# Repacking the sorted-value and running-sum table: interleaved ranks, four rows per pair, narrower rows, five tables, new masks and index arithmetic

A Trainium2 kernel in Tile, reviewed for correctness before it was run.

## The reference

~~~python
import numpy as np
import jax
import jax.numpy as jnp
def _softmax(x, axis=-1):
    return jax.nn.softmax(x, axis=axis)
def _gelu(x):
    return jax.nn.gelu(x, approximate=True)
def _silu(x):
    return jax.nn.silu(x)
def _sigmoid(x):
    return jax.nn.sigmoid(x)
def _layernorm(x, axis=-1, eps=1e-5):
    m = jnp.mean(x, axis=axis, keepdims=True)
    v = jnp.var(x, axis=axis, keepdims=True)
    return (x - m) / jnp.sqrt(v + eps)
def _scatter_add(tgt, idx, src, axis=0):
    return tgt.at[idx].add(src)
def _segment_sum(src, seg, n):
    return jax.ops.segment_sum(src, seg, n)
kernel_name = 'mk_adj_preln_d2_adj_1024_4aee23'
def setup_inputs(seed: int = 0):
    np.random.seed(seed)
    _w = jnp.asarray
    def _rec_inputs():
        import jax
        import jax.numpy as jnp
        _gk = jax.random.key(seed)
        x = -0.0003929 + 0.9999 * jax.random.normal(jax.random.fold_in(_gk, 1), (32, 512, 1024), jnp.float32)
        _a = jax.random.bernoulli(jax.random.fold_in(_gk, 2), 0.015625, (512, 512))
        _a = jnp.logical_or(_a, jnp.swapaxes(_a, -1, -2))
        _a = jnp.logical_or(_a, jnp.eye(512, dtype=bool))
        _af = _a.astype(jnp.float32)
        _af = _af * jax.random.uniform(jax.random.fold_in(_gk, 3), (512, 512), jnp.float32, 0.05, 0.198159)
        adj = _af
        return x, adj
    x, adj = _rec_inputs()
    def _L0_gnn_setup():
        import jax, jax.numpy as jnp
        import numpy as np
        NEG_SLOPE = 0.01
        key = jax.random.key(seed)
        k1, k2, k3, k4, k5 = jax.random.split(key, 5)
        B, C, N, O = (32, 512, 1024, 512)
        x = jax.random.normal(k1, (B, C, N), dtype=jnp.float32)
        wq = jax.random.normal(k2, (C,), dtype=jnp.float32) * (1.0 / np.sqrt(C))
        wk = jax.random.normal(k3, (C,), dtype=jnp.float32) * (1.0 / np.sqrt(C))
        wm = jax.random.normal(k4, (O, C), dtype=jnp.float32) * (1.0 / np.sqrt(C))
        bm = jax.random.normal(k5, (O,), dtype=jnp.float32) * 0.01
        return {'x': x, 'wq': wq, 'wk': wk, 'wm': wm, 'bm': bm}
    _L0_gnn_all = _L0_gnn_setup()
    _L0_gnn_in = {k: v for k, v in _L0_gnn_all.items() if k in ('wq', 'wk', 'bm', )}
    del _L0_gnn_all
    def _L1_gnn_setup():
        import jax, jax.numpy as jnp
        import numpy as np
        DIM = 199
        K_HOP = 3
        def _khop_support(n, k):
            A = np.eye(n, dtype=np.float64)
            idx = np.arange(n)
            A[idx, (idx + 1) % n] = 1.0
            A[(idx + 1) % n, idx] = 1.0
            S = np.linalg.matrix_power(A, k)
            return (S > 0).astype(np.float32)
        key = jax.random.key(seed)
        kx, kk = jax.random.split(key)
        batch, n, f = (256, DIM, 1024)
        x = jax.random.normal(kx, (batch, n, f), dtype=jnp.float32)
        support = jnp.asarray(_khop_support(n, K_HOP))
        limit = float(np.sqrt(6.0 / (n + n)))
        kernel = jax.random.uniform(kk, (n, n), minval=-limit, maxval=limit, dtype=jnp.float32)
        bias = jnp.zeros((f,), dtype=jnp.float32)
        return {'x': x, 'support': support, 'kernel': kernel, 'bias': bias}
    _L1_gnn_all = _L1_gnn_setup()
    _L1_gnn_in = {k: v for k, v in _L1_gnn_all.items() if k in ('bias', )}
    del _L1_gnn_all
    return {
        "x": x,
        "adj": adj,
        "L0_gnn_wq": _L0_gnn_in["wq"],
        "L0_gnn_wk": _L0_gnn_in["wk"],
        "L0_gnn_bm": _L0_gnn_in["bm"],
        "L1_gnn_bias": _L1_gnn_in["bias"],
    }
def reference(x, adj, L0_gnn_wq, L0_gnn_wk, L0_gnn_bm, L1_gnn_bias):
    import jax
    import jax.numpy as jnp
    def _L0_gnn_ref(x, wq, wk, wm, bm):
        import jax, jax.numpy as jnp
        import numpy as np
        NEG_SLOPE = 0.01
        q = jnp.einsum('c,bcn->bn', wq, x)
        k = jnp.einsum('c,bcn->bn', wk, x)
        scores = q[:, None, :] + k[:, :, None]
        scores = jnp.where(scores > 0, scores, NEG_SLOPE * scores)
        att = jax.nn.softmax(scores, axis=-1)
        agg = jnp.einsum('bcn,bmn->bcm', x, att)
        out = jnp.einsum('oc,bcm->bom', wm, agg) + bm[None, :, None]
        return jax.nn.relu(out)
    def _L1_gnn_ref(x, support, kernel, bias):
        import jax, jax.numpy as jnp
        import numpy as np
        DIM = 199
        K_HOP = 3
        def _khop_support(n, k):
            A = np.eye(n, dtype=np.float64)
            idx = np.arange(n)
            A[idx, (idx + 1) % n] = 1.0
            A[(idx + 1) % n, idx] = 1.0
            S = np.linalg.matrix_power(A, k)
            return (S > 0).astype(np.float32)
        W = support * kernel
        out = jnp.einsum('bnf,nm->bmf', x, W)
        out = out + bias
        return out
    h = jnp.maximum(_layernorm(x, axis=-1), 0.0)
    x = x + _L0_gnn_ref(h, L0_gnn_wq, L0_gnn_wk, adj, L0_gnn_bm)
    h = jnp.maximum(_layernorm(x, axis=-1), 0.0)
    x = x + _L1_gnn_ref(h, adj, adj, L1_gnn_bias)
    return x
~~~

## The kernel before

This version passed the check below.

~~~python
from contextlib import ExitStack
import concourse.bass as bass
import concourse.tile as tile
from concourse import mybir
from concourse.bass import ts
from concourse.masks import make_identity, make_lower_triangular, make_upper_triangular
from concourse._compat import with_exitstack
F32 = mybir.dt.float32
U8 = mybir.dt.uint8
U32 = mybir.dt.uint32
AF = mybir.ActivationFunctionType
ALU = mybir.AluOpType
AX = mybir.AxisListType
P = 128
HALF = 512
SLOPE = 0.01
EPS = 1e-5
DATA = 126
PAIRS = 63
QUAD = 32
ROUND = 12582912.0
FAR = -1.0e30
TABLES = 6
ROWS = 18
QROWS = 4
PLAN = {
    "adjacency": (-108.2,),
    "biases": (103.637,),
    "columns": (-0.644,),
    "combine": (
        295.175, 296.981, 297.681, 298.56, 293.456, 294.898, 296.312, 299.441, 298.758,
        299.991, 297.356, 298.478, 299.289, 299.451, 296.18, 297.782,
    ),
    "compare_mask": (-39.924,),
    "divide": (279.776,),
    "excess": (274.084,),
    "factors": (31.052,),
    "fetch": (71.51,),
    "finish": (356.071, 361.635, 372.571, 377.123, 391.802, 417.732, 398.837, 420.531),
    "from_rows": (87.236,),
    "gather": (260.35, 264.453, 263.071, 264.447, 267.501, 263.458, 263.983, 262.344),
    "holes": (-60, -50, -40, -30, -20, -10),
    "later": (82.669,),
    "lift": (343.707, 352.288, 361.264, 350.629),
    "load0": (-132.547,),
    "load1": (-83.561,),
    "load2": (-110.642,),
    "load3": (-58.45,),
    "lower": (25.135, 20.956, 15.44, 19.087, 14.733, 13.756, 46.166, 37.237),
    "masks": (-18.987,),
    "norm0": (-31.509,),
    "norm1": (326.35,),
    "pads": (-73.925, -73.9, -73.8, -73.7, -73.6, -73.5),
    "propagate": (346.423, 349.207, 352.169, 365.765, 371.233, 382.761, 381.981, 389.706),
    "rank": (17.984, 18.872, 20.129, 19.992, 25.594, 25.16, 26.367, 26.318),
    "reload0": (283.236,),
    "reload1": (289.947,),
    "reload2": (275.592,),
    "reload3": (294.126,),
    "relu0": (-21.389, -21.25, -20.652, -20.617),
    "relu1": (336.308, 336.463, 336.836, 338.53),
    "row": (1.149,),
    "scan": (88.672, 94.082, 102.974, 119.344, 135.342, 151.67, 171.394, 183.726, 197.836),
    "scatter": (49.236, 49.927, 49.759, 49.383, 53.226, 50.436, 50.301, 52.611),
    "scores": (-2.312,),
    "slopes0": (-23.106,),
    "slopes1": (327.104,),
    "spread": (10.418, 15.798, 4.081, 13.981, 26.765, 25.953, 18.654, 18.733),
    "square": (58.25,),
    "stationary": (82.87, 113.617, 158.362),
    "stats0": (-66.042, -57.278, -62.987, -37.25),
    "stats1": (317.836, 318.803, 321.449, 320.562),
    "sums": (90.354, 96.928, 115.433, 127.043, 139.894, 157.148, 175.982, 190.223, 211.407),
    "to_rows": (21.507, 28.041),
    "totals": (87.7,),
    "turn0": (305.575, 305.673, 305.631, 305.894),
    "turn1": (311.888, 311.406, 311.889, 311.693),
    "turn_adjacency": (-56.308,),
    "value": (4.654, 14.383, -2.141, 4.319, 19.868, 19.769, 15.801, 17.456),
    "weigh": (288.834, 288.645, 287.955, 288.582, 291.515, 291.657, 292.795, 290.433),
    "weights": (79.137,),
}
FIRST = {
    "columns": ((-42.337, 0), (-5.231, 0), (-2.394, 0), (1.4, 0), (-0.267, 0)),
    "combine": (
        (1.654, -0.5293), (1.005, -0.3379), (12.151, -0.5389), (4.662, 1.8664), (-2.717, -0.8902),
    ),
    "divide": ((-6.522, 0), (2.121, 0), (-5.673, 0), (4.125, 0), (-1.132, 0)),
    "excess": ((-1.018, 0), (2.997, 0), (-2.579, 0), (2.459, 0), (2.332, 0)),
    "factors": ((12.008, 0), (36.085, 0), (20.556, 0), (-17.001, 0), (38.59, 0)),
    "fetch": ((-13.827, 0), (-9.161, 0), (-4.562, 0), (-10.853, 0), (-1.955, 0)),
    "finish": (
        (-7.71, -0.5057), (2.749, -0.1853), (2.024, 0.1345), (-9.528, -0.7581), (-1.467, 0.1212),
    ),
    "from_rows": ((-16.545, 0), (143.901, 0), (-18.52, 0), (2.567, 0), (44.362, 0)),
    "gather": (
        (-9.577, -0.9485), (-11.32, -0.6577), (-4.449, 0.1722), (-9.629, -0.1251), (0.796, 0.0714),
    ),
    "later": ((-7.518, 0), (-7.347, 0), (-5.042, 0), (-3.972, 0), (4.883, 0)),
    "lift": (
        (18.493, -0.0414), (7.449, -0.8273), (15.021, 1.1896), (12.507, -0.3341), (13.391, 1.5716),
    ),
    "load0": ((-55.083, 0), (-28.454, 0), (-82.787, 0), (-89.755, 0), (-8.172, 0)),
    "load1": ((-101.05, 0), (-75.105, 0), (-63.613, 0), (-51.655, 0), (-0.85, 0)),
    "load2": ((-75.638, 0), (-49.315, 0), (-74.213, 0), (-72.717, 0), (-4.898, 0)),
    "load3": ((-124.613, 0), (-99.018, 0), (-53.784, 0), (-32.124, 0), (2.903, 0)),
    "lower": (
        (-42.973, -0.9302), (-15.708, -0.6946), (-9.312, -0.2971), (10.582, -0.0696), (34.856, -0.2988),
    ),
    "norm0": ((-83.601, 0), (-72.105, 0), (-7.68, 0), (-14.053, 0), (-0.379, 0)),
    "norm1": ((7.168, 0), (3.555, 0), (4, 0), (0.017, 0), (-5.5, 0)),
    "propagate": (
        (2.872, -0.6898), (4.018, -0.2375), (-1.06, -0.345), (-1.214, -0.2813), (-1.309, -0.0657),
    ),
    "rank": (
        (-28.589, 0.7379), (-2.87, -0.0721), (-9.055, 1.3394), (2.403, 0.1874), (-13.459, 0.0458),
    ),
    "reload0": ((-6.546, 0), (6.572, 0), (3.271, 0), (5.826, 0), (-6.189, 0)),
    "reload1": ((-1.43, 0), (8.813, 0), (6.594, 0), (3.913, 0), (-1.301, 0)),
    "reload2": ((-12.374, 0), (4.019, 0), (-0.514, 0), (8.006, 0), (-11.757, 0)),
    "reload3": ((1.756, 0), (10.208, 0), (8.663, 0), (2.721, 0), (1.743, 0)),
    "relu0": (
        (-45.821, -0.4234), (-30.012, 0.2683), (5.354, 1.299), (-1.745, 0.0153), (3.565, -0.5324),
    ),
    "relu1": (
        (9.188, 0.8499), (2.193, -0.013), (10.49, -0.8921), (-4.148, -0.0533), (5.006, -0.1977),
    ),
    "row": ((-24.758, 0), (-11.86, 0), (-11.402, 0), (-3.047, 0), (-12.236, 0)),
    "scan": (
        (-10.549, -0.0092), (-6.067, 0.0274), (-9.758, -0.1074), (-3.442, 0.0619), (-0.102, -0.002),
    ),
    "scatter": (
        (-17.315, 0.2618), (-11.153, 0.1679), (0.523, -0.1955), (-0.018, 0.156), (10.696, 0.3981),
    ),
    "scores": ((-62.327, 0), (-16.533, 0), (-8.214, 0), (-8.615, 0), (-9.042, 0)),
    "slopes0": ((-60.963, 0), (-35.582, 0), (0.527, 0), (-21.398, 0), (0.491, 0)),
    "slopes1": ((7.724, 0), (5.221, 0), (19.376, 0), (1.394, 0), (7.329, 0)),
    "spread": (
        (-20.028, 0.1376), (-6.015, 0.992), (8.718, 0.232), (10.947, -0.0528), (-1.297, 0.1468),
    ),
    "stationary": (
        (-9.533, -0.0517), (-0.489, 0.0893), (-5.756, -0.1735), (-6.449, -0.1248), (4.497, -0.0251),
    ),
    "stats0": (
        (-104.674, 0.702), (-77.356, 0.023), (-31.203, 0.8527), (-27.97, 0.4148), (-4.885, 0.5116),
    ),
    "stats1": (
        (1.142, 1.1308), (0.139, -0.1099), (5.326, 1.0258), (1.699, -0.7252), (-0.894, -0.2163),
    ),
    "sums": (
        (-8.312, -0.031), (-5.309, 0.0498), (-7.225, -0.0992), (-0.666, 0.0426), (1.428, -0.0107),
    ),
    "to_rows": (
        (-22.19, 0.5865), (-4.005, -0.1384), (-1.537, -0.1666), (6.658, -0.9288), (6.396, -0.6681),
    ),
    "totals": ((-8.637, 0), (-5.524, 0), (-8.905, 0), (-5.244, 0), (1.382, 0)),
    "turn0": ((-0.966, 0.9178), (2.05, 1.1944), (5.507, -0.2416), (13.541, 1.3559), (6.422, 0.711)),
    "turn1": (
        (-5.235, 2.5311), (3.046, 0.3048), (6.19, 0.6659), (-2.074, -0.6081), (-2.371, 1.8837),
    ),
    "value": (
        (-38.477, -0.2052), (-18.574, 0.6364), (-1.298, 0.5607), (-3.097, 0.6813), (-5.339, -0.0078),
    ),
    "weigh": (
        (-11.307, 0.6182), (-3.966, -0.0933), (3.637, 0.3643), (2.741, 0.6417), (-2.168, 0.2103),
    ),
    "weights": ((-7.839, 0), (-5.68, 0), (-3.274, 0), (-1.31, 0), (1.823, 0)),
}
LAST = {
    "columns": ((7.408, 0), (2.218, 0), (11.624, 0), (6.617, 0), (9.298, 0)),
    "combine": (
        (184.23, -0.647), (7.018, -0.6426), (4.54, 0.7582), (4.732, 1.7176), (6.572, -0.8403),
    ),
    "divide": ((175.719, 0), (2.439, 0), (-3.673, 0), (2.742, 0), (4.328, 0)),
    "excess": ((172.709, 0), (3.234, 0), (1.536, 0), (-5.245, 0), (8.713, 0)),
    "factors": ((-5.036, 0), (-12.606, 0), (17.188, 0), (-12.641, 0), (7.562, 0)),
    "fetch": ((5.667, 0), (1.995, 0), (5.156, 0), (-1.217, 0), (1.341, 0)),
    "finish": (
        (752.974, -0.831), (173.796, 0.1634), (35.432, 0.5906), (9.597, -0.1536), (9.066, 0.2434),
    ),
    "from_rows": ((25.9, 0), (-8.653, 0), (58.217, 0), (-28.261, 0), (43.051, 0)),
    "gather": (
        (101.051, 0.216), (-8.639, -0.072), (-5.087, 1.1752), (-14.123, 0.4665), (-2.602, 0.5368),
    ),
    "later": ((0.737, 0), (-1.136, 0), (1.467, 0), (-1.907, 0), (0.849, 0)),
    "lift": (
        (672.474, -0.1486), (148.041, 0.9567), (2.069, -0.3739), (-5.116, -0.8497), (9.866, -0.3635),
    ),
    "load0": ((12.482, 0), (-10.446, 0), (10.113, 0), (26.477, 0), (12.881, 0)),
    "load1": ((8.565, 0), (-2.916, 0), (7.683, 0), (3.901, 0), (9.225, 0)),
    "load2": ((10.73, 0), (-7.079, 0), (9.026, 0), (16.382, 0), (11.246, 0)),
    "load3": ((6.556, 0), (0.944, 0), (6.437, 0), (-7.671, 0), (7.352, 0)),
    "lower": ((7.891, 0.7606), (5.91, 0.0675), (6.632, -0.3221), (4.185, 0.085), (-8.584, -0.9119)),
    "norm0": ((5.676, 0), (-5.611, 0), (-9.183, 0), (7.298, 0), (0.139, 0)),
    "norm1": ((475.687, 0), (28.063, 0), (6.859, 0), (-1.332, 0), (5.794, 0)),
    "propagate": (
        (596.703, -0.8376), (163.809, 0.449), (19.838, 0.2381), (11.729, 0.2555), (5.899, 0.3903),
    ),
    "rank": (
        (-2.589, 0.6928), (5.461, -0.1937), (0.02, -0.026), (5.847, -0.6285), (-7.144, 0.4027),
    ),
    "reload0": ((186.975, 0), (19.309, 0), (2.616, 0), (-11.068, 0), (1.934, 0)),
    "reload1": ((188.475, 0), (13.938, 0), (8.204, 0), (-5.46, 0), (2.61, 0)),
    "reload2": ((185.266, 0), (25.427, 0), (-3.749, 0), (-17.456, 0), (1.164, 0)),
    "reload3": ((189.41, 0), (10.593, 0), (11.683, 0), (-1.968, 0), (3.031, 0)),
    "relu0": (
        (2.963, -0.0256), (7.12, -0.1679), (8.766, 1.0619), (3.154, -0.8416), (4.866, 2.1596),
    ),
    "relu1": (
        (604.604, 1.7958), (83.629, -0.2152), (11.877, -0.0534), (8.108, -0.7588), (0.579, -0.3608),
    ),
    "row": ((1.346, 0), (1.769, 0), (-4.698, 0), (5.976, 0), (3.349, 0)),
    "scan": (
        (17.801, 0.0161), (-0.943, -0.0277), (1.636, 0.0044), (0.232, 0.0257), (-2.014, -0.0307),
    ),
    "scatter": (
        (5.727, 2.006), (13.436, -0.8758), (-5.468, 2.101), (12.252, -0.4746), (2.744, -0.5779),
    ),
    "scores": ((0.747, 0), (-5.983, 0), (-2.76, 0), (-7.479, 0), (1.955, 0)),
    "slopes0": ((1.024, 0), (2.908, 0), (5.071, 0), (-1.07, 0), (4.948, 0)),
    "slopes1": ((539.731, 0), (58.386, 0), (15.551, 0), (7.223, 0), (6.638, 0)),
    "spread": (
        (7.301, 0.6589), (2.012, -0.1657), (9.697, 0.4379), (7.069, 0.8337), (-3.111, -0.3359),
    ),
    "stationary": (
        (16.724, -0.0169), (3.862, -0.0642), (5.161, -0.0228), (-3.22, -0.0684), (3.518, -0.0444),
    ),
    "stats0": (
        (-5.453, 0.7925), (-17.491, 0.7637), (-12.573, 0.3999), (-14.769, 1.0323), (-13.319, 0.2235),
    ),
    "stats1": (
        (354.084, 1.0639), (9.906, 1.4353), (2.659, 2.2622), (-2.153, -0.4059), (4.657, 0.7732),
    ),
    "sums": ((18.395, 0.0128), (2.363, 0.0252), (3.849, 0.0387), (2.74, 0.0204), (-0.152, 0.0061)),
    "to_rows": (
        (-0.331, 0.1776), (12.054, 0.2426), (14.784, -0.3194), (7.069, -0.8968), (5.378, -0.2223),
    ),
    "totals": ((3.844, 0), (3.459, 0), (-1.478, 0), (1.95, 0), (0.924, 0)),
    "turn0": (
        (265.555, 1.0963), (7.801, -0.9435), (3.039, -0.4779), (3.47, 0.1534), (-0.462, 1.4708),
    ),
    "turn1": (
        (216.713, -0.6256), (3.701, 0.5607), (-0.76, 0.1936), (-0.017, 3.0742), (4.039, 0.0933),
    ),
    "value": (
        (4.347, 0.188), (-0.222, 0.3806), (-0.583, -0.0893), (-2.438, -0.1695), (-3.999, -0.4413),
    ),
    "weigh": (
        (173.986, 1.8669), (11.094, 0.0333), (0.843, -0.3579), (-1.317, 0.3478), (7.763, -0.8627),
    ),
    "weights": ((4.082, 0), (-4.041, 0), (3.658, 0), (-6.152, 0), (-0.666, 0)),
}
DONE = mybir.DependencyInfo(mybir.DependencyClass.Sync, mybir.DependencyReason.DATA)
@with_exitstack
def kernel_body(
    ctx: ExitStack,
    tc: tile.TileContext,
    x: bass.AP,
    adj: bass.AP,
    wq: bass.AP,
    wk: bass.AP,
    bm: bass.AP,
    bias: bass.AP,
    out: bass.AP,
):
    nc = tc.nc
    B, C, N = x.shape
    NC = C // P
    NN = N // P
    NH = N // HALF
    NB = N // DATA + 1
    NQ = N * QUAD // P
    W = C + 16
    HP = P // 2
    const = ctx.enter_context(tc.tile_pool(name="const", bufs=1))
    xp = ctx.enter_context(tc.tile_pool(name="xp", bufs=ROWS))
    vp = ctx.enter_context(tc.tile_pool(name="vp", bufs=8))
    vsp = ctx.enter_context(tc.tile_pool(name="vsp", bufs=5))
    tp = ctx.enter_context(tc.tile_pool(name="tp", bufs=2))
    gp = ctx.enter_context(tc.tile_pool(name="gp", bufs=1))
    wp = ctx.enter_context(tc.tile_pool(name="wp", bufs=1))
    sp = ctx.enter_context(tc.tile_pool(name="sp", bufs=2))
    dr = ctx.enter_context(tc.tile_pool(name="dr", bufs=1, space=bass.MemoryType.DRAM))
    ps = ctx.enter_context(tc.tile_pool(name="ps", bufs=8, space=bass.MemoryType.PSUM))
    def sorted_rows(td, h, n):
        rows = td.rearrange("(h p k) w -> p h k w", p=P, k=3)
        return rows[:, h : h + n, 2, :]
    ident = const.tile([P, P], F32, name="ident")
    make_identity(nc, ident)
    wqk = const.tile([P, NC, QUAD], F32, name="wqk")
    nc.vector.memset(wqk, 0.0)
    nc.scalar.dma_start(wqk[:, :, 0], wq.rearrange("(c p) -> p c", p=P))
    nc.scalar.dma_start(wqk[:, :, 1], wk.rearrange("(c p) -> p c", p=P))
    eps_sb = const.tile([P, 1], F32, name="eps_sb")
    nc.vector.memset(eps_sb, EPS)
    nc.scalar.preload_act_table_set("natural_log_exp_and_others")
    bm_sb = const.tile([P, NC], F32, name="bm_sb")
    nc.scalar.dma_start(bm_sb, bm.rearrange("(c p) -> p c", p=P))
    nbm = const.tile([P, NC], F32, name="nbm")
    bias_sb = const.tile([P, N], F32, name="bias_sb")
    before = const.tile([P, P], F32, name="before")
    mask_a = const.tile([P, HP], F32, name="mask_a")
    mask_b = const.tile([P, HP], F32, name="mask_b")
    ones = const.tile([P, 1], F32, name="ones")
    runs = const.tile([P, 2 * (NB + 1)], F32, name="runs")
    wmT = const.tile([P, NC, C], F32, name="wmT")
    wsq = const.tile([P, NC, C], F32, name="wsq")
    tds = [dr.tile([6 * NB * HP, W], F32, name=f"td_{i}") for i in range(TABLES)]
    qds = [dr.tile([P // QUAD, NQ], F32, name=f"qd_{i}") for i in range(QROWS)]
    def adjacency(s):
        s.adj = gp.tile([P, NC, C], F32, tag="G", name="adjn")
        nc.sync.dma_start(s.adj, adj.rearrange("(r p) c -> p r c", p=P))
    def turn_adjacency(s):
        for c in range(NC):
            pt = bank(f"pt_{c}")
            for o in range(NC):
                nc.tensor.transpose(pt[:, ts(o, P)], s.adj[:, o, ts(c, P)], ident)
            nc.scalar.copy(wmT[:, c, :], pt)
    def square(s):
        nc.gpsimd.tensor_tensor(wsq, s.adj, s.adj, ALU.mult)
    def biases(s):
        nc.sync.dma_start(bias_sb, bias.partition_broadcast(P))
        nc.vector.tensor_scalar(nbm, bm_sb, -1.0, None, ALU.mult)
    def pads(s, i):
        pad = vp.tile([P, W], F32, tag="v", name=f"pad_{i}")
        nc.vector.memset(pad, 0.0)
        nc.vector.memset(pad[:, C:W], FAR)
        for o in range(2):
            nc.sync.dma_start(sorted_rows(tds[i], 0, NB - 1)[o * HP], pad[0 : NB - 1, :])
        nc.sync.dma_start(sorted_rows(tds[i], NB - 1, 1)[:, 0], pad)
    def holes(s, i):
        rows = tds[i].rearrange("(h o s k) w -> o s h (k w)", o=2, s=HP, k=3)
        z = vsp.tile([P, 3, W], F32, tag="vs", name=f"z_{i}").rearrange("p k w -> p (k w)")
        nc.gpsimd.memset(z[0:HP, 0 : 2 * W], 0.0)
        nc.sync.dma_start(
            rows[1, :, :, 0 : 2 * W],
            z[0:HP, 0 : 2 * W].unsqueeze(1).broadcast_to([HP, NB, 2 * W]),
        )
    def compare_mask(s):
        make_lower_triangular(nc, before, diag=False)
    def masks(s):
        low = vp.tile([P, P], F32, tag="v", name="low")
        make_lower_triangular(nc, low, diag=True)
        up = vp.tile([P, P], F32, tag="v", name="up")
        make_upper_triangular(nc, up, diag=False)
        nc.vector.tensor_copy(mask_a[0:HP, :], before[0:HP, 0:HP])
        nc.vector.tensor_copy(mask_a[HP:P, :], low[HP:P, HP:P])
        nc.vector.tensor_copy(mask_b[0:HP, :], up[0:HP, 0:HP])
        nc.vector.tensor_copy(mask_b[HP:P, :], up[HP:P, HP:P])
        nc.vector.memset(mask_b[:, 0:1], 1.0)
        nc.vector.memset(mask_a[0:1, :], 1.0)
        nc.vector.memset(mask_b[HP : HP + 1, :], 1.0)
        nc.vector.memset(ones, 1.0)
        nc.vector.memset(runs, 1.0)
        nc.vector.memset(runs[:, NB + 1 : NB + 2], 0.0)
    def bank(name):
        return ps.tile([P, HALF], F32, tag="bank", name=name)
    steps = []
    class Batch:
        pass
    def load(s, c):
        t = xp.tile([P, N], F32, tag="x", name=f"x_{s.b}_{c}")
        nc.sync.dma_start(t, x[s.b, ts(c, P), :])
        s.x[c] = t
    def reload(s, c):
        t = xp.tile([P, N], F32, tag="x", name=f"y_{s.b}_{c}")
        nc.sync.dma_start(t, x[s.b, ts(c, P), :])
        s.x[c] = t
    def stats(s, layer, c):
        if c == 0:
            s.mv = sp.tile([P, NC, 2], F32, tag=f"mv{layer}", name=f"mv{layer}_{s.b}")
        st = sp.tile([P, NH, 6], F32, tag=f"st{layer}", name=f"st{layer}_{s.b}_{c}")
        for i in range(NH):
            nc.vector.bn_stats(st[:, i, :], s.x[c][:, ts(i, HALF)])
        nc.vector.bn_aggr(s.mv[:, c, :], st.rearrange("p i s -> p (i s)"))
    def norm(s, layer):
        s.std = sp.tile([P, NC], F32, tag=f"std{layer}", name=f"std{layer}_{s.b}")
        nc.scalar.activation(s.std, s.mv[:, :, 1], AF.Ln, bias=eps_sb)
        s.rstd = sp.tile([P, NC], F32, tag=f"rstd{layer}", name=f"rstd{layer}_{s.b}")
        nc.scalar.activation(s.rstd, s.std, AF.Exp, scale=-0.5)
    def slopes(s, layer):
        t = sp.tile([P, NC], F32, tag=f"step{layer}", name=f"step{layer}_{s.b}")
        nc.vector.scalar_tensor_tensor(t, s.mv[:, :, 1], EPS, s.rstd, ALU.add, ALU.mult)
        nc.vector.scalar_tensor_tensor(t, t, -0.5, s.rstd, ALU.mult, ALU.mult)
        nc.vector.scalar_tensor_tensor(s.rstd, t, 1.5, s.rstd, ALU.add, ALU.mult)
        s.nmr = sp.tile([P, NC], F32, tag=f"nmr{layer}", name=f"nmr{layer}_{s.b}")
        nc.vector.scalar_tensor_tensor(s.nmr, s.mv[:, :, 0], -1.0, s.rstd, ALU.mult, ALU.mult)
        s.h = {}
    def relu(s, layer, c):
        h = s.x[c]
        if layer == 1:
            h = xp.tile([P, N], F32, tag="x", name=f"h_{s.b}_{c}")
        nc.scalar.activation(
            h, s.x[c], AF.Relu, bias=s.nmr[:, c : c + 1], scale=s.rstd[:, c : c + 1]
        )
        s.h[c] = h
    def lift(s, c):
        nc.vector.tensor_tensor(s.x[c], s.x[c], bias_sb, ALU.add)
    def scores(s):
        pq = bank(f"pq_{s.b}")[:, 0:NQ]
        for c in range(NC):
            for g in range(P // QUAD):
                nc.tensor.matmul(
                    pq[ts(g, QUAD), :], wqk[:, c, :], s.h[c][:, ts(g, NQ)],
                    start=(c == 0), stop=(c == NC - 1),
                )
        s.qr = wp.tile([P, NQ], F32, tag="junk", name=f"qr_{s.b}")
        nc.scalar.copy(s.qr, pq)
        nc.scalar.dma_start(qds[s.b % QROWS], s.qr[0:P:QUAD, :])
    def row(s):
        s.qrow = wp.tile([P, N], F32, tag="qrow", name=f"qrow_{s.b}")
        qd = qds[s.b % QROWS].rearrange("g n -> (g n)")
        nc.scalar.dma_start(s.qrow, qd.partition_broadcast(P))
    def columns(s):
        pr = bank(f"pr_{s.b}")[:, 0:NQ].rearrange("p (i r) -> p i r", r=P)
        for i in range(NQ // P):
            nc.tensor.transpose(pr[:, i, :], s.qr[:, ts(i, P)], ident)
        s.qk = sp.tile([P, 2, NN], F32, tag="qk", name=f"qk_{s.b}")
        s.cnt = sp.tile([P, 3, NN], F32, tag="cnt", name=f"cnt_{s.b}")
        s.sgn = sp.tile([P, NN], F32, tag="sgn", name=f"sgn_{s.b}")
        for t in range(2):
            nc.vector.tensor_copy(
                s.qk[:, t, :].rearrange("p (g i) -> p g i", i=NQ // P),
                pr.rearrange("p i (g r) -> p g i r", r=QUAD)[:, :, :, t],
            )
    def factors(s):
        qmax = sp.tile([P, 1], F32, tag="qmax", name=f"qmax_{s.b}")
        nc.vector.tensor_reduce(qmax, s.qrow, AX.X, ALU.max)
        s.nq = sp.tile([P, 2], F32, tag="nq", name=f"nq_{s.b}", bufs=3)
        nc.vector.tensor_scalar(s.nq[:, 0:1], qmax, -1.0, None, ALU.mult)
        nc.vector.tensor_scalar(s.nq[:, 1:2], qmax, -SLOPE, None, ALU.mult)
        s.top = sp.tile([P, NN], F32, tag="top", name=f"top_{s.b}")
        nc.vector.tensor_scalar(s.top, s.qk[:, 1, :], qmax, 0.0, ALU.add, ALU.max)
        s.B = sp.tile([P, NN], F32, tag="B", name=f"B_{s.b}", bufs=6)
        nc.scalar.activation(s.B, s.top, AF.Exp, scale=SLOPE - 1.0)
    def rank(s, j):
        qc = s.qk[:, 0, j : j + 1]
        junk = wp.tile([P, N], U8, tag="junk", name=f"junk_{s.b}_{j}")
        first = 0.0
        if j:
            nc.vector.tensor_scalar(
                junk[:, 0 : j * P], s.qrow[:, 0 : j * P], qc, None, ALU.is_le, ALU.add,
                accum_out=s.cnt[:, 0, j : j + 1],
            )
            first = s.cnt[:, 0, j : j + 1]
        nc.vector.tensor_scalar(
            junk[:, j * P :], s.qrow[:, j * P :], qc, first, ALU.is_lt, ALU.add,
            accum_out=s.cnt[:, 1, j : j + 1],
        )
        nc.vector.scalar_tensor_tensor(
            junk[:, ts(j, P)], s.qrow[:, ts(j, P)], qc, before, ALU.is_equal, ALU.mult,
            accum_out=s.cnt[:, 2, j : j + 1],
        )
    def lower(s, j):
        junk = wp.tile([P, N], U8, tag="junk2", name=f"junk2_{s.b}_{j}")
        nc.scalar.activation(
            junk, s.qrow, AF.Sign, bias=s.qk[:, 1, j : j + 1], accum_out=s.sgn[:, j : j + 1]
        )
    def pairs(rk, name, s):
        n = rk.shape[1]
        pair = sp.tile([P, n], F32, tag=f"pair{name}", name=f"pair{name}_{s.b}")
        nc.vector.tensor_scalar(pair, rk, 0.5, -0.25, ALU.mult, ALU.add)
        nc.vector.tensor_scalar(pair, pair, ROUND, -ROUND, ALU.add, ALU.add)
        block = sp.tile([P, n], F32, tag=f"block{name}", name=f"block{name}_{s.b}")
        nc.vector.tensor_scalar(
            block, pair, 1.0 / PAIRS, 0.5 / PAIRS - 0.5, ALU.mult, ALU.add
        )
        nc.vector.tensor_scalar(block, block, ROUND, -ROUND, ALU.add, ALU.add)
        return pair, block
    def to_rows(s, i):
        n = NN // 2
        j = slice(i * n, i * n + n)
        rk = sp.tile([P, n], F32, tag="rk", name=f"rk_{s.b}_{i}")
        nc.vector.tensor_tensor(rk, s.cnt[:, 1, j], s.cnt[:, 2, j], ALU.add)
        pair, block = pairs(rk, "q", s)
        odd = 3.0 * HP
        nc.vector.tensor_scalar(rk, rk, odd, 5.0, ALU.mult, ALU.add)
        nc.vector.scalar_tensor_tensor(rk, pair, 3.0 - 2.0 * odd, rk, ALU.mult, ALU.add)
        s.idx[i] = sp.tile([P, n], U32, tag="idx", name=f"idx_{s.b}_{i}", bufs=4)
        nc.vector.scalar_tensor_tensor(
            s.idx[i], block, 3.0 * (P - PAIRS), rk, ALU.mult, ALU.add
        )
    def from_rows(s):
        rk = sp.tile([P, NN], F32, tag="rk2", name=f"rk2_{s.b}")
        nc.vector.tensor_scalar(rk, s.sgn, -0.5, N / 2.0, ALU.mult, ALU.add)
        nc.vector.tensor_scalar(rk, rk, ROUND, -ROUND, ALU.add, ALU.add)
        pair, block = pairs(rk, "r", s)
        s.idg = sp.tile([P, NN], U32, tag="idg", name=f"idg_{s.b}", bufs=5)
        nc.vector.tensor_scalar(block, block, float(P - PAIRS), 1.0, ALU.mult, ALU.add)
        nc.vector.tensor_tensor(s.idg, pair, block, ALU.add)
        nc.vector.scalar_tensor_tensor(rk, pair, -2.0, rk, ALU.mult, ALU.add)
        s.arg = sp.tile([P, 2, NN], F32, tag="arg", name=f"arg_{s.b}", bufs=5)
        nc.vector.tensor_scalar(s.arg[:, 0, :], rk, SLOPE - 1.0, 1.0, ALU.mult, ALU.add)
        nc.vector.tensor_tensor(rk, rk, s.top, ALU.mult)
        nc.vector.tensor_scalar(rk, rk, SLOPE - 1.0, None, ALU.mult)
        nc.vector.scalar_tensor_tensor(
            s.arg[:, 1, :], s.arg[:, 0, :], s.nq[:, 0:1], rk, ALU.mult, ALU.add
        )
    def value(s, j):
        pv = bank(f"pv_{s.b}_{j}")
        for c in range(NC):
            nc.tensor.matmul(
                pv, s.h[c][:, ts(j, P)], wmT[:, c, :], start=(c == 0), stop=(c == NC - 1)
            )
        s.pv[j] = pv
    def spread(s, j):
        v = vp.tile([P, W], F32, tag="v", name=f"v_{s.b}_{j}")
        nc.scalar.copy(v[:, 0:C], s.pv.pop(j))
        s.v[j] = v
    def scatter(s, j):
        v = s.v.pop(j)
        nc.gpsimd.tensor_copy(v[:, C:W], s.qk[:, 0, j : j + 1].broadcast_to([P, W - C]))
        i = nc.gpsimd.indirect_dma_start(
            tds[s.b % TABLES][:, :],
            bass.IndirectOffsetOnAxis(ap=s.idx[j // 4][:, j % 4 : j % 4 + 1], axis=0),
            v[:, :], None,
        )
        for k in s.sc:
            tc.declare_no_dep(
                i.ins, k, query=mybir.DependencyQuery.ANY_SYNC, reason="ranks differ, so rows do"
            )
        s.sc.append(i.ins)
    def fetch(s):
        for i in range(NB // 3):
            t = vsp.tile([P, 3, W], F32, tag="vs", name=f"vs_{s.b}_{i}")
            s.vs += [t[:, n, :] for n in range(3)]
            s.vt.append(t)
            d = nc.sync.dma_start(t, sorted_rows(tds[s.b % TABLES], 3 * i, 3))
            for k in s.sc:
                tc.add_manual_dep(d.ins, k.name, DONE, reason="any of them may hold a row")
    def weights(s):
        s.wz = sp.tile([P, 2, NB + 1], F32, tag="w", name=f"w_{s.b}")
        s.w = s.wz[:, :, 1:]
        nc.scalar.copy(s.wz[:, :, 0], runs[:, NB + 1 : NB + 2].broadcast_to([P, 2]))
        for i, t in enumerate(s.vt):
            nc.scalar.activation(
                s.w[:, 0, ts(NB // 3 - 1 - i, 3)], t[:, ::-1, C], AF.Exp, bias=s.nq[:, 0:1]
            )
            nc.scalar.activation(
                s.w[:, 1, ts(i, 3)], t[:, :, C], AF.Exp, bias=s.nq[:, 1:2], scale=SLOPE
            )
    def later(s):
        s.wc = sp.tile([P, 2, NB], F32, tag="wc", name=f"wc_{s.b}")
        for k in range(2):
            row = k * HP
            nc.vector.tensor_scalar(
                s.wc[:, k, :], s.w[:, k, :], ident[:, row : row + 1], None, ALU.add
            )
        s.e = sp.tile([P, 2, NB + 1], F32, tag="e", name=f"e_{s.b}")
        nc.vector.tensor_tensor_scan(
            s.e.rearrange("p k g -> p (k g)"), runs, s.wz.rearrange("p k g -> p (k g)"),
            0.0, ALU.mult, ALU.add,
        )
    def totals(s):
        pd = bank(f"pd_{s.b}")[:, 0:NB]
        for k, mask in enumerate((mask_a, mask_b)):
            nc.tensor.matmul(pd[ts(k, HP), :], mask, s.w[:, k, :], start=True, stop=False)
            nc.tensor.matmul(
                pd[ts(k, HP), :], ones.broadcast_to([P, HP]), s.e[:, k, 0:NB], start=False, stop=True
            )
        s.den = sp.tile([P, NB], F32, tag="den", name=f"den_{s.b}")
        nc.vector.tensor_copy(s.den, pd)
    def stationary(s, i):
        m = sp.tile([P, 3, 2, HP], F32, tag="sm", name=f"sm_{s.b}_{i}")
        for k, mask in enumerate((mask_a, mask_b)):
            w = s.wc[:, k, i : i + 3]
            nc.gpsimd.tensor_tensor(
                m[:, :, k, :], mask.unsqueeze(1).broadcast_to([P, 3, HP]),
                w.unsqueeze(2).broadcast_to([P, 3, HP]), ALU.mult,
            )
        for n in range(3):
            s.sm[i + n] = m[:, n]
    def scan(s, i):
        p = bank(f"sc_{s.b}_{i}")
        m = s.sm.pop(i)
        ha, hb = NB - 1 - i, i
        if ha == hb:
            both = m.rearrange("p k r -> p (k r)")
            nc.tensor.matmul(p, both, s.vs[ha][:, 0:C], start=True, stop=True)
        else:
            for k, h in enumerate((ha, hb)):
                nc.tensor.matmul(
                    p[ts(k, HP), :], m[:, k, :], s.vs[h][:, 0:C], start=True, stop=True
                )
        s.pt[i] = p
    def sums(s, i):
        p = s.pt.pop(i)
        ha, hb = NB - 1 - i, i
        if i < NB - 1:
            nc.scalar.copy(s.vs[ha - 1][0:1, 0:C], p[0:1, :])
            nc.scalar.copy(s.vs[hb + 1][HP : HP + 1, 0:C], p[HP : HP + 1, :])
        t = tp.tile([P, W], F32, tag="t", name=f"t_{s.b}_{i}")
        nc.scalar.copy(t[:, 0:C], p)
        nc.scalar.copy(t[:, C:W], s.den[:, i : i + 1].broadcast_to([P, W - C]))
        td = tds[s.b % TABLES].rearrange("(s k) w -> s k w", k=3)
        nc.sync.dma_start(td[ts(2 * ha, HP), 0, :], t[0:HP, :])
        nc.sync.dma_start(td[ts(2 * hb, HP), 1, :], t[HP:P, :])
    def gather(s, j):
        if j == 0:
            s.g = gp.tile([P, NN, 3 * W], F32, tag="G", name=f"g_{s.b}")
        nc.gpsimd.indirect_dma_start(
            s.g[:, j, :], None,
            tds[s.b % TABLES].rearrange("(s k) w -> s (k w)", k=3),
            bass.IndirectOffsetOnAxis(ap=s.idg[:, j : j + 1], axis=0),
        )
    def excess(s):
        s.cf = sp.tile([P, 3, NN], F32, tag="cf", name=f"cf_{s.b}")
        c = s.cf[:, 2, :]
        nc.vector.tensor_tensor(c, s.g[:, :, 3 * W - 1], s.arg[:, 0, :], ALU.mult)
        nc.vector.tensor_tensor(c, c, s.arg[:, 1, :], ALU.add)
        nc.scalar.activation(c, c, AF.Exp)
    def divide(s):
        g, cf = s.g, s.cf
        den = sp.tile([P, NN], F32, tag="dn", name=f"dn_{s.b}")
        nc.vector.tensor_tensor(den, g[:, :, 2 * W - 1], s.B, ALU.mult)
        nc.vector.tensor_tensor(den, den, g[:, :, W - 1], ALU.add)
        nc.vector.tensor_tensor(den, den, cf[:, 2, :], ALU.add)
        nc.vector.reciprocal(cf[:, 0, :], den)
        nc.vector.tensor_tensor(cf[:, 1, :], cf[:, 0, :], s.B, ALU.mult)
        nc.vector.tensor_tensor(cf[:, 2, :], cf[:, 0, :], cf[:, 2, :], ALU.mult)
    def weigh(s, j):
        r = s.g[:, j, 0:C]
        nc.scalar.mul(r, r, s.cf[:, 0, j : j + 1])
    def combine(s, j, k):
        r = s.g[:, j, 0:C]
        nc.vector.scalar_tensor_tensor(
            r, s.g[:, j, k * W : k * W + C], s.cf[:, k, j : j + 1], r, ALU.mult, ALU.add
        )
    def turn(s, i, o):
        pt = bank(f"tr_{s.b}_{i}_{o}")
        for j in range(4):
            nc.tensor.transpose(pt[:, ts(j, P)], s.g[:, 4 * i + j, ts(o, P)], ident)
        xh = s.x[o][:, ts(i, HALF)]
        nc.vector.scalar_tensor_tensor(xh, pt, nbm[:, o : o + 1], xh, ALU.max, ALU.add)
    def propagate(s, c, i):
        pg = bank(f"pg_{s.b}_{c}_{i}")
        for r in range(NC):
            nc.tensor.matmul(
                pg, wsq[:, r, ts(c, P)], s.h[r][:, ts(i, HALF)],
                start=(r == 0), stop=(r == NC - 1),
            )
        s.pg[c, i] = pg
    def finish(s, c, i):
        xh = s.x[c][:, ts(i, HALF)]
        nc.vector.scalar_tensor_tensor(
            xh, s.pg.pop((c, i)), bm_sb[:, c : c + 1], xh, ALU.add, ALU.add
        )
        if i == NH - 1:
            nc.sync.dma_start(out[s.b, ts(c, P), :], s.x[c])
    T = 80.647
    def plan(s, f, name, *lead, args=None):
        times = PLAN[name]
        mean = sum(times) / len(times)
        shift, stretch = 0, 0
        if s.b < len(FIRST.get(name, ())):
            shift, stretch = FIRST[name][s.b]
        elif B - 1 - s.b < len(LAST.get(name, ())):
            shift, stretch = LAST[name][B - 1 - s.b]
        for n, t in enumerate(times):
            t = s.b * T + t + shift + stretch * (t - mean)
            steps.append((t, len(steps), f, (s, *lead, *(args[n] if args else (n,)))))
    def all_of(a, b):
        return [(i, k) for i in range(a) for k in b]
    for b in range(B):
        s = Batch()
        s.b, s.pv, s.v, s.sm, s.pt, s.pg = b, {}, {}, {}, {}, {}
        s.x, s.idx, s.vs, s.vt, s.sc = {}, {}, [], [], []
        if b == 0:
            for f in (
                adjacency, turn_adjacency, square, biases, compare_mask, masks,
            ):
                plan(s, f, f.__name__, args=((),))
            plan(s, pads, "pads")
            plan(s, holes, "holes")
        for f in (
            lift, rank, lower, value, spread, scatter, to_rows, scan, sums, gather, weigh,
        ):
            plan(s, f, f.__name__)
        for f in (
            scores, row, columns, factors, from_rows, fetch, weights, later, totals, excess,
            divide,
        ):
            plan(s, f, f.__name__, args=((),))
        for c in range(NC):
            plan(s, load, f"load{c}", c, args=((),))
            plan(s, reload, f"reload{c}", c, args=((),))
        for l in range(2):
            plan(s, norm, f"norm{l}", l, args=((),))
            plan(s, slopes, f"slopes{l}", l, args=((),))
            plan(s, stats, f"stats{l}", l)
            plan(s, relu, f"relu{l}", l)
        for i in range(NH):
            plan(s, turn, f"turn{i}", i)
        plan(s, stationary, "stationary", args=((0,), (3,), (6,)))
        for f in (propagate, finish):
            plan(s, f, f.__name__, args=all_of(NC, range(NH)))
        plan(s, combine, "combine", args=all_of(NN, (1, 2)))
    steps.sort(key=lambda e: e[:2])
    with tc.manual_schedule():
        for _, _, f, args in steps:
            f(*args)
_INS = ["x", "adj", "L0_gnn_wq", "L0_gnn_wk", "L0_gnn_bm", "L1_gnn_bias"]
def kernel(**inputs):
    import numpy as _np
    import concourse.bacc as _bacc
    import concourse.tile as _tile
    from concourse import mybir as _mybir
    from concourse.bass_utils import run_bass_kernel_spmd as _run
    nc = _bacc.Bacc("TRN2", target_bir_lowering=False, num_devices=1)
    arrays, args = {}, []
    for name in _INS:
        a = _np.ascontiguousarray(inputs[name])
        arrays[f"in_{name}_dram"] = a
        args.append(
            nc.dram_tensor(f"in_{name}_dram", a.shape, _mybir.dt.from_np(a.dtype), kind="ExternalInput").ap()
        )
    shape = inputs["x"].shape
    args.append(nc.dram_tensor("out_0_dram", shape, _mybir.dt.float32, kind="ExternalOutput").ap())
    with _tile.TileContext(nc) as tc:
        kernel_body(tc, *args)
    r = _run(nc, [arrays], core_ids=[0])
    return r.results[0]["out_0_dram"]
~~~

## The change

The change packs the DRAM table more tightly. Each pair of ranks owns four consecutive rows: suffix sum, first sorted row, prefix sum, second sorted row. Ranks are stored in order with two pad rows per 64, so the scatter and gather indices get simpler and the zero-filled holes are no longer needed. The row width drops from C+16 to C+1, and one table fewer is kept. The gather still fetches three adjacent rows per output column: suffix sum, the boundary row and prefix sum.

~~~diff
--- before.py
+++ after.py
@@ -14,14 +14,13 @@
 P = 128
 HALF = 512
 SLOPE = 0.01
 EPS = 1e-5
-DATA = 126
-PAIRS = 63
+RUN = 31
 QUAD = 32
 ROUND = 12582912.0
 FAR = -1.0e30
-TABLES = 6
+TABLES = 5
 ROWS = 18
 QROWS = 4
 PLAN = {
     "adjacency": (-108.2,),
@@ -38,9 +37,8 @@
     "fetch": (71.51,),
     "finish": (356.071, 361.635, 372.571, 377.123, 391.802, 417.732, 398.837, 420.531),
     "from_rows": (87.236,),
     "gather": (260.35, 264.453, 263.071, 264.447, 267.501, 263.458, 263.983, 262.344),
-    "holes": (-60, -50, -40, -30, -20, -10),
     "later": (82.669,),
     "lift": (343.707, 352.288, 361.264, 350.629),
     "load0": (-132.547,),
     "load1": (-83.561,),
@@ -49,9 +47,9 @@
     "lower": (25.135, 20.956, 15.44, 19.087, 14.733, 13.756, 46.166, 37.237),
     "masks": (-18.987,),
     "norm0": (-31.509,),
     "norm1": (326.35,),
-    "pads": (-73.925, -73.9, -73.8, -73.7, -73.6, -73.5),
+    "pads": (-73.925, -73.9, -73.8, -73.7, -73.6),
     "propagate": (346.423, 349.207, 352.169, 365.765, 371.233, 382.761, 381.981, 389.706),
     "rank": (17.984, 18.872, 20.129, 19.992, 25.594, 25.16, 26.367, 26.318),
     "reload0": (283.236,),
     "reload1": (289.947,),
@@ -267,11 +265,11 @@
     B, C, N = x.shape
     NC = C // P
     NN = N // P
     NH = N // HALF
-    NB = N // DATA + 1
+    NB = N // (4 * RUN) + 1
     NQ = N * QUAD // P
-    W = C + 16
+    W = C + 1
     HP = P // 2
     const = ctx.enter_context(tc.tile_pool(name="const", bufs=1))
     xp = ctx.enter_context(tc.tile_pool(name="xp", bufs=ROWS))
     vp = ctx.enter_context(tc.tile_pool(name="vp", bufs=8))
@@ -282,10 +280,10 @@
     sp = ctx.enter_context(tc.tile_pool(name="sp", bufs=2))
     dr = ctx.enter_context(tc.tile_pool(name="dr", bufs=1, space=bass.MemoryType.DRAM))
     ps = ctx.enter_context(tc.tile_pool(name="ps", bufs=8, space=bass.MemoryType.PSUM))
     def sorted_rows(td, h, n):
-        rows = td.rearrange("(h p k) w -> p h k w", p=P, k=3)
-        return rows[:, h : h + n, 2, :]
+        rows = td.rearrange("(h p k) w -> p h k w", p=P, k=2)
+        return rows[:, h : h + n, 1, :]
     ident = const.tile([P, P], F32, name="ident")
     make_identity(nc, ident)
     wqk = const.tile([P, NC, QUAD], F32, name="wqk")
     nc.vector.memset(wqk, 0.0)
@@ -304,9 +302,9 @@
     ones = const.tile([P, 1], F32, name="ones")
     runs = const.tile([P, 2 * (NB + 1)], F32, name="runs")
     wmT = const.tile([P, NC, C], F32, name="wmT")
     wsq = const.tile([P, NC, C], F32, name="wsq")
-    tds = [dr.tile([6 * NB * HP, W], F32, name=f"td_{i}") for i in range(TABLES)]
+    tds = [dr.tile([4 * NB * HP, W], F32, name=f"td_{i}") for i in range(TABLES)]
     qds = [dr.tile([P // QUAD, NQ], F32, name=f"qd_{i}") for i in range(QROWS)]
     def adjacency(s):
         s.adj = gp.tile([P, NC, C], F32, tag="G", name="adjn")
         nc.sync.dma_start(s.adj, adj.rearrange("(r p) c -> p r c", p=P))
@@ -323,31 +321,21 @@
         nc.vector.tensor_scalar(nbm, bm_sb, -1.0, None, ALU.mult)
     def pads(s, i):
         pad = vp.tile([P, W], F32, tag="v", name=f"pad_{i}")
         nc.vector.memset(pad, 0.0)
-        nc.vector.memset(pad[:, C:W], FAR)
-        for o in range(2):
-            nc.sync.dma_start(sorted_rows(tds[i], 0, NB - 1)[o * HP], pad[0 : NB - 1, :])
+        nc.vector.memset(pad[:, C : C + 1], FAR)
+        halves = tds[i].rearrange("(g o k) w -> g o k w", o=HP, k=2)[0 : 2 * (NB - 1), 0:2, 1, :]
+        nc.sync.dma_start(halves, pad[0 : 2 * (NB - 1), :].unsqueeze(1).broadcast_to([2 * (NB - 1), 2, W]))
         nc.sync.dma_start(sorted_rows(tds[i], NB - 1, 1)[:, 0], pad)
-    def holes(s, i):
-        rows = tds[i].rearrange("(h o s k) w -> o s h (k w)", o=2, s=HP, k=3)
-        z = vsp.tile([P, 3, W], F32, tag="vs", name=f"z_{i}").rearrange("p k w -> p (k w)")
-        nc.gpsimd.memset(z[0:HP, 0 : 2 * W], 0.0)
-        nc.sync.dma_start(
-            rows[1, :, :, 0 : 2 * W],
-            z[0:HP, 0 : 2 * W].unsqueeze(1).broadcast_to([HP, NB, 2 * W]),
-        )
     def compare_mask(s):
         make_lower_triangular(nc, before, diag=False)
     def masks(s):
-        low = vp.tile([P, P], F32, tag="v", name="low")
-        make_lower_triangular(nc, low, diag=True)
-        up = vp.tile([P, P], F32, tag="v", name="up")
-        make_upper_triangular(nc, up, diag=False)
-        nc.vector.tensor_copy(mask_a[0:HP, :], before[0:HP, 0:HP])
-        nc.vector.tensor_copy(mask_a[HP:P, :], low[HP:P, HP:P])
-        nc.vector.tensor_copy(mask_b[0:HP, :], up[0:HP, 0:HP])
-        nc.vector.tensor_copy(mask_b[HP:P, :], up[HP:P, HP:P])
+        for mask, k in ((mask_a, 1), (mask_b, -1)):
+            nc.vector.memset(mask, 1.0)
+            nc.gpsimd.affine_select(
+                out=mask, in_=mask, compare_op=ALU.is_gt, fill=0.0, base=0, pattern=[[-2 * k, HP]],
+                channel_multiplier=k,
+            )
         nc.vector.memset(mask_b[:, 0:1], 1.0)
         nc.vector.memset(mask_a[0:1, :], 1.0)
         nc.vector.memset(mask_b[HP : HP + 1, :], 1.0)
         nc.vector.memset(ones, 1.0)
@@ -455,40 +443,30 @@
         junk = wp.tile([P, N], U8, tag="junk2", name=f"junk2_{s.b}_{j}")
         nc.scalar.activation(
             junk, s.qrow, AF.Sign, bias=s.qk[:, 1, j : j + 1], accum_out=s.sgn[:, j : j + 1]
         )
-    def pairs(rk, name, s):
-        n = rk.shape[1]
-        pair = sp.tile([P, n], F32, tag=f"pair{name}", name=f"pair{name}_{s.b}")
-        nc.vector.tensor_scalar(pair, rk, 0.5, -0.25, ALU.mult, ALU.add)
-        nc.vector.tensor_scalar(pair, pair, ROUND, -ROUND, ALU.add, ALU.add)
-        block = sp.tile([P, n], F32, tag=f"block{name}", name=f"block{name}_{s.b}")
-        nc.vector.tensor_scalar(
-            block, pair, 1.0 / PAIRS, 0.5 / PAIRS - 0.5, ALU.mult, ALU.add
-        )
-        nc.vector.tensor_scalar(block, block, ROUND, -ROUND, ALU.add, ALU.add)
-        return pair, block
+    def floor(rk, n, name, s):
+        f = sp.tile([P, rk.shape[1]], F32, tag=f"floor{name}", name=f"floor{name}_{s.b}")
+        nc.vector.tensor_scalar(f, rk, 1.0 / n, 0.5 / n - 0.5, ALU.mult, ALU.add)
+        nc.vector.tensor_scalar(f, f, ROUND, -ROUND, ALU.add, ALU.add)
+        return f
     def to_rows(s, i):
         n = NN // 2
         j = slice(i * n, i * n + n)
         rk = sp.tile([P, n], F32, tag="rk", name=f"rk_{s.b}_{i}")
         nc.vector.tensor_tensor(rk, s.cnt[:, 1, j], s.cnt[:, 2, j], ALU.add)
-        pair, block = pairs(rk, "q", s)
-        odd = 3.0 * HP
-        nc.vector.tensor_scalar(rk, rk, odd, 5.0, ALU.mult, ALU.add)
-        nc.vector.scalar_tensor_tensor(rk, pair, 3.0 - 2.0 * odd, rk, ALU.mult, ALU.add)
+        f = floor(rk, 2 * RUN, "q", s)
+        nc.vector.tensor_scalar(rk, rk, 2.0, 5.0, ALU.mult, ALU.add)
         s.idx[i] = sp.tile([P, n], U32, tag="idx", name=f"idx_{s.b}_{i}", bufs=4)
-        nc.vector.scalar_tensor_tensor(
-            s.idx[i], block, 3.0 * (P - PAIRS), rk, ALU.mult, ALU.add
-        )
+        nc.vector.scalar_tensor_tensor(s.idx[i], f, 4.0, rk, ALU.mult, ALU.add)
     def from_rows(s):
         rk = sp.tile([P, NN], F32, tag="rk2", name=f"rk2_{s.b}")
         nc.vector.tensor_scalar(rk, s.sgn, -0.5, N / 2.0, ALU.mult, ALU.add)
         nc.vector.tensor_scalar(rk, rk, ROUND, -ROUND, ALU.add, ALU.add)
-        pair, block = pairs(rk, "r", s)
+        pair = floor(rk, 2, "p", s)
+        f = floor(pair, RUN, "r", s)
         s.idg = sp.tile([P, NN], U32, tag="idg", name=f"idg_{s.b}", bufs=5)
-        nc.vector.tensor_scalar(block, block, float(P - PAIRS), 1.0, ALU.mult, ALU.add)
-        nc.vector.tensor_tensor(s.idg, pair, block, ALU.add)
+        nc.vector.scalar_tensor_tensor(s.idg, f, 1.0, pair, ALU.add, ALU.add)
         nc.vector.scalar_tensor_tensor(rk, pair, -2.0, rk, ALU.mult, ALU.add)
         s.arg = sp.tile([P, 2, NN], F32, tag="arg", name=f"arg_{s.b}", bufs=5)
         nc.vector.tensor_scalar(s.arg[:, 0, :], rk, SLOPE - 1.0, 1.0, ALU.mult, ALU.add)
         nc.vector.tensor_tensor(rk, rk, s.top, ALU.mult)
@@ -508,9 +486,9 @@
         nc.scalar.copy(v[:, 0:C], s.pv.pop(j))
         s.v[j] = v
     def scatter(s, j):
         v = s.v.pop(j)
-        nc.gpsimd.tensor_copy(v[:, C:W], s.qk[:, 0, j : j + 1].broadcast_to([P, W - C]))
+        nc.gpsimd.tensor_copy(v[:, C:W], s.qk[:, 0, j : j + 1])
         i = nc.gpsimd.indirect_dma_start(
             tds[s.b % TABLES][:, :],
             bass.IndirectOffsetOnAxis(ap=s.idx[j // 4][:, j % 4 : j % 4 + 1], axis=0),
             v[:, :], None,
@@ -590,35 +568,35 @@
             nc.scalar.copy(s.vs[ha - 1][0:1, 0:C], p[0:1, :])
             nc.scalar.copy(s.vs[hb + 1][HP : HP + 1, 0:C], p[HP : HP + 1, :])
         t = tp.tile([P, W], F32, tag="t", name=f"t_{s.b}_{i}")
         nc.scalar.copy(t[:, 0:C], p)
-        nc.scalar.copy(t[:, C:W], s.den[:, i : i + 1].broadcast_to([P, W - C]))
-        td = tds[s.b % TABLES].rearrange("(s k) w -> s k w", k=3)
-        nc.sync.dma_start(td[ts(2 * ha, HP), 0, :], t[0:HP, :])
-        nc.sync.dma_start(td[ts(2 * hb, HP), 1, :], t[HP:P, :])
+        nc.scalar.copy(t[:, C:W], s.den[:, i : i + 1])
+        td = tds[s.b % TABLES].rearrange("(s k) w -> s k w", k=4)
+        nc.sync.dma_start(td[ts(ha, HP), 0, :], t[0:HP, :])
+        nc.sync.dma_start(td[ts(hb, HP), 2, :], t[HP:P, :])
     def gather(s, j):
         if j == 0:
             s.g = gp.tile([P, NN, 3 * W], F32, tag="G", name=f"g_{s.b}")
         nc.gpsimd.indirect_dma_start(
             s.g[:, j, :], None,
-            tds[s.b % TABLES].rearrange("(s k) w -> s (k w)", k=3),
-            bass.IndirectOffsetOnAxis(ap=s.idg[:, j : j + 1], axis=0),
+            tds[s.b % TABLES].rearrange("(s k) w -> s k w", k=3),
+            bass.IndirectOffsetOnAxis(ap=s.idg[:, j : j + 1], axis=1),
         )
     def excess(s):
         s.cf = sp.tile([P, 3, NN], F32, tag="cf", name=f"cf_{s.b}")
-        c = s.cf[:, 2, :]
-        nc.vector.tensor_tensor(c, s.g[:, :, 3 * W - 1], s.arg[:, 0, :], ALU.mult)
+        c = s.cf[:, 1, :]
+        nc.vector.tensor_tensor(c, s.g[:, :, 2 * W - 1], s.arg[:, 0, :], ALU.mult)
         nc.vector.tensor_tensor(c, c, s.arg[:, 1, :], ALU.add)
         nc.scalar.activation(c, c, AF.Exp)
     def divide(s):
         g, cf = s.g, s.cf
         den = sp.tile([P, NN], F32, tag="dn", name=f"dn_{s.b}")
-        nc.vector.tensor_tensor(den, g[:, :, 2 * W - 1], s.B, ALU.mult)
+        nc.vector.tensor_tensor(den, g[:, :, 3 * W - 1], s.B, ALU.mult)
         nc.vector.tensor_tensor(den, den, g[:, :, W - 1], ALU.add)
-        nc.vector.tensor_tensor(den, den, cf[:, 2, :], ALU.add)
+        nc.vector.tensor_tensor(den, den, cf[:, 1, :], ALU.add)
         nc.vector.reciprocal(cf[:, 0, :], den)
-        nc.vector.tensor_tensor(cf[:, 1, :], cf[:, 0, :], s.B, ALU.mult)
-        nc.vector.tensor_tensor(cf[:, 2, :], cf[:, 0, :], cf[:, 2, :], ALU.mult)
+        nc.vector.tensor_tensor(cf[:, 2, :], cf[:, 0, :], s.B, ALU.mult)
+        nc.vector.tensor_tensor(cf[:, 1, :], cf[:, 0, :], cf[:, 1, :], ALU.mult)
     def weigh(s, j):
         r = s.g[:, j, 0:C]
         nc.scalar.mul(r, r, s.cf[:, 0, j : j + 1])
     def combine(s, j, k):
@@ -670,9 +648,8 @@
                 adjacency, turn_adjacency, square, biases, compare_mask, masks,
             ):
                 plan(s, f, f.__name__, args=((),))
             plan(s, pads, "pads")
-            plan(s, holes, "holes")
         for f in (
             lift, rank, lower, value, spread, scatter, to_rows, scan, sums, gather, weigh,
         ):
             plan(s, f, f.__name__)
~~~

## The check

The check is the build for the chip, then a run in the instruction-level simulator with its race detector on. The run must end, and the outputs must be finite and agree with the reference within bounds. The ways it can end:

A. it passes
B. a data race: two accesses to the same memory (SBUF, PSUM or DRAM) that nothing orders, a PSUM bank conflict among them
C. a semaphore race: a wait that different increments can meet, or an increment or clear that is not ordered with a wait and can change what the wait sees
D. deadlock or hang: instructions wait on each other for ever, whether the build finds the cycle, the simulator stops, or the run times out
E. NaN or inf turns up in an output or on the way
F. wrong values: finite, but they differ from the reference by more than the check allows
G. a read of memory that was never written or still holds another tile's data, or an access out of bounds
H. the build refuses the kernel: no space, an operand or instruction that the hardware rules do not allow, or a check of the builder such as low-precision accumulation
I. the chip stops the program with an error

## The review, before the run

**Table coverage, safe.** NB = 1024 // 124 + 1 = 9. Each table has 4·9·64 = 2304 rows, that is 576 groups of four.
- `sums` writes rows 4s and 4s+2 for every s, because `ha` and `hb` each run over all nine blocks.
- Odd rows hold 1152 sorted positions. `pads` fills the first two of each of 16 groups of 64, and all of block 8. `scatter` fills the rest.
- Dropping `holes` therefore leaves no unwritten row.

**Scatter index, safe.** Rank r belongs at sorted position r + 2·floor(r/62) + 2, which is table row 2r + 4f + 5. The two `to_rows` instructions compute exactly that. The largest position is 1057, inside the padded last block. The `floor` calls keep their argument within 0.492 of the integer before the ROUND trick, so they are exact.

**Masks and carries, safe.**
- `affine_select` keeps p > 2r for `mask_a` and p < 2r for `mask_b`, which matches the interleaved order.
- Partitions 0 and 64 are pads with key FAR, so their exp weight is 0. `later` adds 1 only at the matching partition.
- A carry of the other direction left in a shared `vs` tile is therefore multiplied by 0.

**Columns, consistent.** With W = 513, W-1 is the suffix denominator, 2W-1 the boundary key and 3W-1 the prefix denominator. `excess` and `divide` were reordered to match.

**Ordering and slots, safe.**
- `fetch` still carries manual dependencies on all scatters.
- Table b+5 is scattered near 50 + 5·80.6 = 453, well after gather b near 264, so five tables do not reverse the issue order.
- The SBUF tiles shrink, and the PSUM tile shapes and bank use do not change.

**Gather, the least trusted place.** `from_rows` computes `idg = pair + floor(pair/31) + 1`, which runs from 1 to 529. This is the four-row group number, so the read must start at table row 4·idg. The source is now:

`tds[...].rearrange("(s k) w -> s k w", k=3)` with `axis=1`

- One step on axis 1 of [768, 3, W] is W elements, one table row. Nothing multiplies the index by four, neither in `from_rows` nor in this view.
- A step on axis 0 would be 3W, which is also wrong. In the old kernel the axis-0 step of 3W matched the three-row slot.
- For pair 5, idg = 6. The wanted rows are 24, 25, 26. The rows read are 6, 7, 8: prefix sum of group 1, its second sorted row, suffix sum of group 2.

The rows read stay below 532, so they are inside the table and written. The failure then shows in the values.
- When idg mod 4 = 3, the three rows are sorted, suffix sum, sorted. Column 2W-1 then holds a suffix denominator instead of a key.
- q has a deviation near 0.58, so the sum of exp(q − qmax) over 1024 columns is roughly 120 to 190. These low rows hold nearly all of it.
- For even rank, `arg[:,0]` is 1, and `excess` evaluates about exp(120 or more), beyond fp32's limit near 88.7. The result is inf.
- idg mod 4 = 1 does the same with prefix denominators up to about 250.
- In `divide`, den becomes inf and its reciprocal 0. `cf[:, 1]` = 0 · inf = NaN, which `combine` and the transposes carry towards the output.

If the offset on axis 1 is checked against its extent of 3, it would instead stop as an out-of-bounds access. A builder restriction on the axis is also possible. If the max in `turn` hides the NaN, the outputs would be finite but wrong.

Chances: A 6%, B 3%, C 1%, D 2%, E 54%, F 17%, G 9%, H 7%, I 1%.

Forecast: E

## The result

The version produced NaN or inf.

~~~text
NonfiniteError: dt.float32@cf_0_1425_set+8:[[24, 128], [1, 8]]_acted has 258 nonfinite elements, 25.1953125%
~~~

## The repair

A later version passed the same check. Against the failing version:

~~~diff
--- before.py
+++ after.py
@@ -465,7 +465,8 @@
         pair = floor(rk, 2, "p", s)
         f = floor(pair, RUN, "r", s)
         s.idg = sp.tile([P, NN], U32, tag="idg", name=f"idg_{s.b}", bufs=5)
-        nc.vector.scalar_tensor_tensor(s.idg, f, 1.0, pair, ALU.add, ALU.add)
+        nc.vector.tensor_tensor(f, f, pair, ALU.add)
+        nc.vector.tensor_scalar(s.idg, f, 4.0, 4.0, ALU.mult, ALU.add)
         nc.vector.scalar_tensor_tensor(rk, pair, -2.0, rk, ALU.mult, ALU.add)
         s.arg = sp.tile([P, 2, NN], F32, tag="arg", name=f"arg_{s.b}", bufs=5)
         nc.vector.tensor_scalar(s.arg[:, 0, :], rk, SLOPE - 1.0, 1.0, ALU.mult, ALU.add)
~~~

## Why

**The fault.** The index is counted in groups of four rows, but the address is stepped in single rows. After the change a pair of ranks owns table rows 4g to 4g+3: suffix sum, first sorted row, prefix sum, second sorted row. `from_rows` computes g:

`nc.vector.scalar_tensor_tensor(s.idg, f, 1.0, pair, ALU.add, ALU.add)`

This is pair + floor(pair/31) + 1, from 1 to 529. `gather` applies it through

`tds[s.b % TABLES].rearrange("(s k) w -> s k w", k=3)`

with `axis=1`, where one step is W elements, one table row. Nothing multiplies by four. The read should start at row 4g and starts at row g. In the kernel before, the view `"(s k) w -> s (k w)"` on axis 0 stepped 3W, exactly one three-row slot, so an unscaled slot number was right there.

**How the message comes about.** NN is 8, so `cf_0` at `+8` with pattern `[[24, 128], [1, 8]]` is `s.cf[:, 1, :]` of batch 0. The suffix `_acted` points to the activation `nc.scalar.activation(c, c, AF.Exp)` in `excess`.

Its input is `s.g[:, :, 2 * W - 1]` times `s.arg[:, 0, :]` plus `s.arg[:, 1, :]`; the first of these is the last column of the middle row fetched, row g+1.
- If g is even, row g+1 is odd, a sorted row. Its last column is a key or FAR, so the exponent is not large and positive. The result is finite but belongs to another pair.
- If g is odd, row g+1 is a suffix or prefix row. Its last column is a denominator, a sum over many columns.

`arg[:, 0]` is 1 for an even rank and 0.01 for an odd one. With an even rank the exponent is the denominator minus qmax. All rows read lie below 532. There a suffix row still holds nearly the whole sum, estimated at 120 to 190, and a prefix row reaches about 250 near the top of that range. fp32 exp overflows near 88.7. With an odd rank the factor 0.01 keeps the exponent small.

Odd g and even rank is about a quarter of the columns. The tool counted 258 of 1024, 25.2%. The check stopped here, before `divide` could turn infinity into NaN.

**The repair.**

`nc.vector.tensor_tensor(f, f, pair, ALU.add)`

`nc.vector.tensor_scalar(s.idg, f, 4.0, 4.0, ALU.mult, ALU.add)`

These give 4·(f + pair) + 4, which is 4·(f + pair + 1): the first row of the group. The largest is 2116, so the read ends at row 2118 of 2304. All values are small integers, exact in fp32. `f` is not used afterwards, so overwriting it is harmless. Both lines belong to the cure. It is a real one: every column now fetches its own suffix row, boundary row and prefix row, and that version passed the whole check. The view and `axis=1` in `gather` stayed as they were, which confirms that axis 1 steps one row.

**Not settled.** The message gives only a count. It does not say which columns overflowed, or whether the elements were inf or NaN. Prefix rows of the lowest groups (by estimate about the first 45 of the 133 groups reached) hold sums too small to overflow, and how many columns read them depends on the data, so the quarter is a close fit and not a proof column by column.

## On a chip

Yes: the wrong row address follows from the code's own arithmetic and no checker is involved, so a chip would also fetch another pair's rows and give wrong output. What the chip's `Exp` returns for a finite argument this large is not shown; that it maps +Inf to +Inf is on the page "ScalarE: Activation LUTs".

## The review in hindsight

The review named the cause and chose the right letter. The deciding step was to compare units: "One step on axis 1 of [768, 3, W] is W elements, one table row. Nothing multiplies the index by four". It then asked what lies in column 2W-1 of the row actually fetched, and that separated E from F and G: the rows are inside the table and written, but half of the middle rows hold sums instead of keys. Combined with even rank it implies about a quarter of the columns, which the tool's 25.2% matches, although the review did not write the fraction down.

One statement is too broad: "idg mod 4 = 1 does the same with prefix denominators up to about 250". For the lowest groups the prefix sum is far below 88.7 and the exponent stays finite. It also left the term `-qmax` out of the exponent. Neither changes the outcome. The later chain through `divide` was not reached, because the tool stopped at the Exp.

## What to carry to other kernels

When a table's slot size changes, write down the unit of every index and the element step of the axis it is applied to, and multiply the two for one concrete entry. Check the writing side and the reading side separately: here the scatter index counts table rows and was recomputed for the new layout, while the gather index counted groups on an axis that steps rows. If a wrong index stays inside written memory, ask what kind of quantity sits there; a sum read as an exponent can overflow to inf and need not merely give a wrong number.
